# A change to a kernel

A Trainium2 kernel in raw Bass. Each change is traced through the code before it is run; then its result is given, and at the end why.

## The kernel

This version passes the check below. Parts that the changes do not touch are left out, as marked.

~~~python
import concourse.bass as bass
from concourse import mybir
from contextlib import ExitStack, contextmanager
F32 = mybir.dt.float32
F32R = mybir.dt.float32r
BF16 = mybir.dt.bfloat16
F16 = mybir.dt.float16
I32 = mybir.dt.int32
ALU = mybir.AluOpType
ACT = mybir.ActivationFunctionType
AXX = mybir.AxisListType.X
P = 128
EPS = 1e-5
MASKED = -1.0e30
class Chain:
    def __init__(self, engine, semaphore):
        self.engine, self.semaphore, self.base, self.n = engine, semaphore, 0, 0
    def start(self, base):
        self.base, self.n = base, 0
    def mark(self, instruction):
        self.n += 1
        instruction.then_inc(self.semaphore, 1)
        return self.base + self.n
    def wait(self, value):
        self.engine.wait_ge(self.semaphore, value)
    def step(self, instruction):
        self.wait(self.mark(instruction))
def moments(nc, ch, stats, mom):
    ch.mark(nc.vector.tensor_tensor(mom[:, 0, :], stats[:, :, 1], stats[:, :, 4], ALU.add))
    ch.mark(nc.vector.tensor_tensor(mom[:, 1, :], stats[:, :, 1], stats[:, :, 4], ALU.subtract))
    ch.step(nc.vector.tensor_tensor(mom[:, 2, :], stats[:, :, 2], stats[:, :, 5], ALU.add))
    ch.mark(nc.vector.tensor_scalar(mom[:, 0, :], mom[:, 0, :], 0.5, None, ALU.mult))
    ch.step(nc.vector.tensor_tensor(mom[:, 1, :], mom[:, 1, :], mom[:, 1, :], ALU.mult))
    ch.step(nc.vector.scalar_tensor_tensor(mom[:, 3, :], mom[:, 2, :], 4.0 / P, mom[:, 1, :], ALU.mult, ALU.add))
@contextmanager
def phase(nc):
    made = []
    def sem(name):
        made.append(nc.alloc_semaphore(name=name))
        return made[-1]
    with ExitStack() as ctx:
        yield ctx, sem
    nc.all_engine_barrier()
    nc.clear_and_free_semaphores(made)
    nc.all_engine_barrier()
class Shapes:
    def __init__(self, x, rel_pos, w1, gate_w):
        self.B, self.S, self.E = x.shape
# ... lines 49 to 53 left out
        self.TILES = self.B * self.QT
        self.N = self.B * self.S
        self.BODY = 8
        self.SLOT_TILES = -(-(2 * self.TILES + self.NE - 1) // self.BODY) * self.BODY
def build(nc, ins, out):
    s = Shapes(ins["L0_attn_a_x"], ins["L0_attn_a_rel_pos"], ins["L0_attn_a_w1"], ins["L0_ffn_gate_w"])
    assert s.E == P and s.QT == 2 and s.H == 16 and s.HD == 8 and s.NE == 8
    with ExitStack() as kept:
        xres = kept.enter_context(nc.sbuf_tensor("xres", [P, s.TILES, s.E], F32))
        ident = kept.enter_context(nc.sbuf_tensor("ident", [P, P], F32))
        identb = kept.enter_context(nc.sbuf_tensor("identb", [P, P], BF16))
        with ExitStack() as mem:
            attention(nc, mem, s, ins, xres, ident, identb)
        with ExitStack() as mem:
# ... lines 68 to 76 stand in the diff
        stored = ctx.enter_context(nc.semaphore("stored"))
        with nc.Block() as block:
            @block.sync
            def _(sp):
                sp.dma_start(out.rearrange("b (t p) e -> p (b t) e", p=P), xres[:]).then_inc(stored, 16)
                sp.wait_ge(stored, 16)
def attention(nc, ctx, s, ins, xres, ident, identb):
    H, HD, FF, B = s.H, s.HD, s.FF, s.B
    AUG = 64
    PAIRS = H // 2
    KROWS, XROWS = 6 * HD, 6 * HD + 2
    VW = 3 * (HD + 1)
    BK = 3 * P
    def sb(name, shape, dt=F32):
        return ctx.enter_context(nc.sbuf_tensor(name, shape, dt))
    def sem(name):
        return ctx.enter_context(nc.semaphore(name))
# ... lines 94 to 107 left out
    x_dram = ins["L0_attn_a_x"].rearrange("b (t p) e -> p (b t) e", p=P)
    with ExitStack() as c2:
        def sb2(name, shape, dt=F32):
            return c2.enter_context(nc.sbuf_tensor(name, shape, dt))
        def sem2(name):
            return c2.enter_context(nc.semaphore(name))
# ... lines 114 to 123 left out
        pw = [c2.enter_context(nc.psum_tensor(f"pw{i}", [P, 512], F32)) for i in range(4)]
        scratch = nc.dram_tensor("rel_padded", (H, 3 * P), F32, kind="Internal").ap()
        hankel = bass.AP(tensor=scratch.tensor, offset=0, ap=[[1, P], [3 * P, H], [1, 2 * P]])
# ... lines 127 to 134 left out
        def col(name):
            return ins[name].rearrange("(p a) -> p a", a=1)
        def row(name):
            t = ins[name]
            return bass.AP(tensor=t.tensor, offset=t.offset, ap=[[0, P], [1, t.shape[0]]])
        with nc.Block() as block:
            @block.sync
            def _(sp):
                sp.wait_ge(padded, 1)
                sp.dma_start(relpad[:, P - 1:P - 1 + s.S], ins["L0_attn_a_rel_pos"][:, 0:s.S]).then_inc(rel_in, 16)
# ... lines 145 to 148 left out
                for q in range(4):
                    n = s.TILES // 4
                    sp.dma_start(xres[:, q * n:(q + 1) * n, :], x_dram[:, q * n:(q + 1) * n, :]).then_inc(x_in, 16)
# ... lines 152 to 154 left out
            def _(act):
                loads = [
                    (wrow[:, 0:3, :], ins["L0_attn_a_in_proj_w"].rearrange("(c p) e -> p c e", p=P)),
                    (wrow[:, 3, :], ins["L0_attn_a_out_w"]),
                    (wrow[:, 4:8, :], ins["L0_attn_a_w1"].rearrange("(c p) e -> p c e", p=P)),
                    (w2row[:], ins["L0_attn_a_w2"]),
                    (gcol[:, 0:1], col("L0_attn_a_ln1_g")), (gcol[:, 1:2], col("L0_attn_a_ln1_b")),
                    (gcol[:, 2:3], col("L0_attn_a_ln2_g")), (gcol[:, 3:4], col("L0_attn_a_ln2_b")),
                    (inb[:], row("L0_attn_a_in_proj_b")), (outb[:], row("L0_attn_a_out_b")),
                    (b2[:], row("L0_attn_a_b2")),
                ] + [(b1ld[:, c:c + 1], ins["L0_attn_a_b1"][c * P:(c + 1) * P].rearrange("(p a) -> p a", a=1))
# ... lines 166 to 279 left out
    T_full, T_free, W_full, W_free = sem("T_full"), sem("T_free"), sem("W_full"), sem("W_free")
    scores_full, maxed_full, maxed_free = sem("scores_full"), sem("maxed_full"), sem("maxed_free")
    biased, exped, lowed, weighed = sem("scores_biased"), sem("exp_done"), sem("low_done"), sem("pv_done")
    O_free = sem("O_free")
    arg1_ready, rs1_ready, xn_ready, xlb_ready, xl_ready = (sem("arg1_ready"), sem("rs1_ready"), sem("xn_ready"),
                                                            sem("xlb_ready"), sem("xl_ready"))
    v_ready, vaug_ready = sem("v_ready"), sem("vaug_ready")
    aug_ready, max_ready = sem("aug_ready"), sem("max_ready")
    on_ready, y1_ready, arg2_ready, rs2_ready = sem("on_ready"), sem("y1_ready"), sem("arg2_ready"), sem("rs2_ready")
    xm_ready, ysum_ready, x_done = sem("xm_ready"), sem("ysum_ready"), sem("x_done")
    vchain, gchain = sem("attn_vector_steps"), sem("attn_gpsimd_steps")
# ... lines 291 to 294 left out
    def maximises(b):
        return not isinstance(b, int) or -1 <= b <= B - 2
# ... lines 297 to 317 left out
    def tile(b, t):
        return xres[:, bass.ds(2 * b + t, 1), :].rearrange("p a e -> p (a e)")
    with nc.Block() as block:
        @block.tensor
        def _(pe):
# ... lines 323 to 361 left out
            def scores_for_max(b, q, j):
# ... lines 363 to 376 left out
                for hh in range(2):
                    rows = slice(AUG * hh, AUG * hh + KROWS)
                    nc.tensor.matmul(r[:, hh, 0:2 * P], qT[rows, q, j, P:2 * P], kT[rows, q, j, :],
                                     start=False, stop=True, skip_group_check=True)
                for hh in range(2):
                    rows = slice(AUG * hh, AUG * hh + KROWS)
# ... lines 383 to 385 left out
            def scores(b, p, j):
# ... lines 387 to 391 left out
                for hh in range(2):
                    rows = slice(AUG * hh, AUG * hh + XROWS)
                    nc.tensor.matmul(r[:, hh, 0:2 * P], kT[rows, p, j, 0:P], qT[rows, p, j, :], start=True, stop=True)
                for hh in range(2):
                    rows = slice(AUG * hh, AUG * hh + XROWS)
# ... lines 397 to 497 left out
        def _(dve):
            ch = Chain(dve, vchain)
            def norm_stats(b, p):
# ... lines 501 to 505 left out
                nc.vector.tensor_scalar(arg[:, 1, :], mv[:, p, 3, :], 0.25 * (1.0 + EPS), EPS * EPS, ALU.mult, ALU.add).then_inc(arg1_ready, 1)
# ... lines 507 to 517 left out
            def take_qkv(b, p):
                if some(b + 1):
                    dve.wait_ge(vaug_ready, b + 1)
                for t, bank, full, free, u in ((0, bankT, T_full, T_free, useT), (1, bankW, W_full, W_free, useW)):
                    dve.wait_ge(full, u("project", b) + 1)
                    nc.vector.tensor_tensor(qkv[:, p, :, t, :], bank[:, 0:3 * s.E].rearrange("p (c e) -> p c e", c=3),
                                            bqkv[:].rearrange("p (c e) -> p c e", c=3), ALU.add).then_inc(free, 1)
                dve.wait_ge(W_free, useW("project", b) + 1)
                dve.wait_ge(T_free, useT("project", b) + 1)
                dve.sem_inc(v_ready, 1)
            def split(b, p, which):
                firsts, seconds, third = (((0, 1, 2), (3, 4), 5), ((0, 3, 5), (1, 4), 2))[which]
                x = heads(qkv[:, p, which, :, :])
                r = heads(rest[:, which, :, :])
                def slot(i):
                    return aug[:, p, which, :, :, i * HD:(i + 1) * HD].rearrange("p t h d -> p (t h) d")
                for i in firsts:
                    last = ch.mark(nc.vector.tensor_copy(slot(i), x))
                ch.wait(last)
                ch.step(nc.vector.tensor_tensor(r, x, slot(firsts[0]), ALU.subtract))
                for i in seconds:
                    last = ch.mark(nc.vector.tensor_copy(slot(i), r))
                ch.wait(last)
                nc.vector.tensor_tensor(slot(third), r, slot(seconds[1]), ALU.subtract).then_inc(aug_ready, 1)
# ... lines 542 to 545 left out
            def reduce_max(b, j):
                dve.wait_ge(maxed_full, 8 * b + j + 1)
                if j == 0 and some(b):
                    dve.wait_ge(max_ready, b)
                nc.vector.reduce_max(mx[:, 2 * j:2 * j + 2, :],
                                     max_banks[:, :, 0:BK].rearrange("p h (k c) -> p h k c", k=3), AXX).then_inc(maxed_free, 1)
# ... lines 552 to 563 left out
            def add_mask(b, j):
# ... lines 565 to 567 left out
                nc.vector.tensor_tensor(ebuf[:, j % 2, :, :], score_banks[:, :, 0:BK], bias32[:, 2 * j:2 * j + 2, :],
                                        ALU.add).then_inc(biased, 1)
# ... lines 570 to 581 left out
            def second_norm(b, p):
                dve.wait_ge(W_full, useW("att", b) + 1)
                dve.wait_ge(xlb_ready, b)
                ch.step(nc.vector.tensor_tensor(y1[:].rearrange("p t e -> p (t e)"), bankW[:, 0:2 * P],
                                                xlb[:, 1 - p, :, :].rearrange("p t e -> p (t e)"), ALU.add))
                dve.sem_inc(W_free, 1)
                dve.sem_inc(y1_ready, 1)
# ... lines 589 to 592 left out
                nc.vector.tensor_scalar(arg2[:], mv2[:, 3, :], 0.25, EPS, ALU.mult, ALU.add).then_inc(arg2_ready, 1)
# ... lines 594 to 599 left out
            def finish(b):
                dve.wait_ge(W_full, useW("down", b) + 1)
                dve.wait_ge(ysum_ready, b)
                nc.vector.tensor_tensor(tiles(b - 1).rearrange("p t e -> p (t e)"), bankW[:, 0:2 * P],
                                        ysum[:].rearrange("p t e -> p (t e)"), ALU.add).then_inc(x_done, 1)
                dve.wait_ge(x_done, b)
                dve.sem_inc(W_free, 1)
            def body(b, p):
# ... lines 608 to 613 stand in the diff
                        if j == 3:
                            second_norm(b, p)
                        if j == 4:
                            second_apply(b)
                    if attends(b) and j == 1:
                        normed_input(b, p)
                    if prepares(b):
                        if j == 1:
                            norm_stats(b, p)
                        if j == 2:
                            norm_apply(b, p)
                        if j == 5:
                            take_qkv(b, p)
# ... lines 627 to 634 stand in the diff
                    finish(b)
                if prepares(b):
                    take_T(b, p, 0)
                if maximises(b):
                    take_max_T(b, p)
                if prepares(b):
                    take_T(b, p, 1)
            dve.sem_inc(O_free, 1)
            dve.sem_inc(biased, 1)
# ... lines 644 to 646 left out
            with dve.Fori(0, (B - 4) // 2) as it:
# ... lines 648 to 653 left out
            ch.start((B - 4) * per + before)
            for b in (B - 3, B - 2, B - 1, B):
                body(b, b % 2)
        @block.scalar
        def _(act):
# ... lines 659 to 677 left out
            def body(b, p):
# ... lines 679 to 703 left out
                if maximises(b):
# ... lines 705 to 709 left out
            with act.Fori(0, (B - 4) // 2) as it:
                body(it * 2 + 1, 1)
                body(it * 2 + 2, 0)
            for b in (B - 3, B - 2, B - 1, B):
                body(b, b % 2)
        @block.gpsimd
        def _(pool):
# ... lines 717 to 753 left out
            def residuals(b):
                pool.wait_ge(y1_ready, b)
                nc.gpsimd.tensor_tensor(ysum[:].rearrange("p t e -> p (t e)"), y1[:].rearrange("p t e -> p (t e)"),
                                        xb2[:].rearrange("p t e -> p (t e)"), ALU.add).then_inc(ysum_ready, 1)
# ... lines 758 to 773 left out
            pool.sem_inc(lowed, 2)
# ... lines 775 to 785 left out
            for b in (B - 3, B - 2, B - 1, B):
                body(b, b % 2)
CH = 4
def expert_weights(nc, ctx, s, ins, ident):
    NE, EF, E = s.NE, s.EF, s.E
    NF = EF // P
    def sb(name, shape, dt=F32):
        return ctx.enter_context(nc.sbuf_tensor(name, shape, dt))
    w = {
# ... lines 795 to 798 left out
        "before": sb("before", [P, P]), "all": sb("all_ones", [P, P]),
        "slots": sb("iota_slots", [P, P], BF16), "ids": sb("token_ids", [P, s.TILES]),
        "tiles": sb("iota_tiles", [P, s.SLOT_TILES], BF16), "bits": sb("expert_bits", [1, s.BODY]), "tilesf": sb("iota_tiles_f", [P, s.SLOT_TILES]),
    }
    with ExitStack() as c2:
        def sb2(name, shape, dt=F32):
            return c2.enter_context(nc.sbuf_tensor(name, shape, dt))
        def sem2(name):
            return c2.enter_context(nc.semaphore(name))
# ... lines 808 to 812 left out
        bank = c2.enter_context(nc.psum_tensor("setup_bank", [P, 512], F32))
# ... lines 814 to 817 left out
        downb = ins["L0_ffn_down_b"]
        with nc.Block() as block:
            @block.sync
            def _(sp):
                sp.dma_start(rrow[:], ins["L0_ffn_router_w"]).then_inc(small, 16)
                sp.dma_start(braw[:, 0:EF], ins["L0_ffn_gate_b"]).then_inc(small, 16)
                sp.dma_start(braw[:, EF:2 * EF], ins["L0_ffn_up_b"]).then_inc(small, 16)
                sp.dma_start(raw[:, :, 0:EF], ins["L0_ffn_gate_w"].rearrange("e d f -> d e f")).then_inc(loaded, 16)
                sp.dma_start(raw[:, :, EF:2 * EF], ins["L0_ffn_up_w"].rearrange("e d f -> d e f")).then_inc(loaded, 16)
                sp.dma_start(w["downb"][:], bass.AP(tensor=downb.tensor, offset=downb.offset,
                                                    ap=[[0, P], [E, NE], [1, E]])).then_inc(loaded, 16)
                sp.dma_start(w["down"][:], ins["L0_ffn_down_w"].rearrange("e (c p) d -> p e c d", p=P)).then_inc(loaded, 16)
# ... lines 830 to 837 left out
            def _(pool):
# ... lines 839 to 841 left out
                nc.gpsimd.iota(w["ids"][:], pattern=[[P, s.TILES]], base=-s.N // 2, channel_multiplier=1,
# ... lines 843 to 857 left out
            def _(pe):
                pe.wait_ge(small, 48)
                nc.tensor.transpose(bank[:, 0:NE], rrow[:], ident[0:NE, 0:NE]).then_inc(full, 1)
            @block.vector
            def _(dve):
# ... lines 863 to 866 left out
                ch.step(nc.vector.tensor_tensor(brest[:], braw[:], bpart[:, 0, :], ALU.subtract))
                ch.step(nc.vector.tensor_copy(bpart[:, 1, :], brest[:]))
                nc.vector.tensor_tensor(bpart[:, 2, :], brest[:], bpart[:, 1, :], ALU.subtract).then_inc(parts, 1)
                dve.wait_ge(full, 1)
                nc.vector.tensor_copy(w["router"][:], bank[:, 0:NE])
                dve.wait_ge(loaded, 64)
                for e in range(NE):
                    ch.step(nc.vector.tensor_copy(w["hi"][:, e, :], raw[:, e, :]))
                    last = ch.mark(nc.vector.tensor_tensor(w["lo"][:, e, :], raw[:, e, :], w["hi"][:, e, :].bitcast(F32),
# ... lines 876 to 892 stand in the diff
    U = s.BODY
    G = 4
    assert ST % U == 0 and NE == 8
    with phase(nc) as (ctx, new_sem):
        def sb(name, shape, dt=F32):
            return ctx.enter_context(nc.sbuf_tensor(tag + name, shape, dt))
        def sem(name):
            return new_sem(tag + name)
        def pb(name):
            return [ctx.enter_context(nc.psum_tensor(f"{tag}{name}{i}", [P, 512], F32)) for i in range(2)]
        index = sb("index", [P, 2, G], I32)
# ... lines 904 to 910 left out
        arrived = [sem(f"rows_arrived{i}") for i in range(G)]
        stored = [sem(f"rows_stored{i}") for i in range(2)]
        xT_full, hi_done, lo_done, gu_full, silu_done, hid_done, hT_full, hT_done, y_full, y_done = (
            sem("xT_full"), sem("hi_done"), sem("lo_done"), sem("gu_full"), sem("silu_done"), sem("hid_done"),
            sem("hT_full"), sem("hT_done"), sem("y_full"), sem("y_done"))
        picked, turns = sem("index_picked"), sem("gather_turns")
        def experts_of(engine, body):
            word = engine.value_load(expert[0:1, bass.ds(body, 1)], min_val=0, max_val=NE ** U - 1)
            return [(word >> (3 * u)) & (NE - 1) for u in range(U)]
        with nc.Block() as block:
            @block.gpsimd
            def _(pool):
                def gather(i, u):
                    if u % G == 0:
                        if not isinstance(i, int):
                            pool.wait_ge(xT_full, i - G)
                        nc.gpsimd.tensor_copy(index[:, (u // G) % 2, :], token[:, bass.ds(i, G)]).then_inc(picked, 1)
                        if isinstance(i, int):
                            pool.wait_ge(picked, i // G + 1)
                        else:
                            pool.wait_ge(picked, pool_it[0] * (U // G) + u // G + 1)
                    if not isinstance(i, int) or i >= G:
                        pool.wait_ge(xT_full, i - G + 1)
                    pool.sem_inc(turns, 1)
                    pool.indirect_dma_start(
                        xg[:, u % G, :], None, normed_dram,
                        bass.IndirectOffsetOnAxis(ap=index[:, (u // G) % 2, u % G:u % G + 1], axis=0),
                    ).then_inc(arrived[u % G], 16)
                pool_it = [None]
                for u in range(U):
                    gather(u, u)
                with pool.Fori(1, ST // U) as it:
                    pool_it[0] = it
                    for u in range(U):
                        gather(it * U + u, u)
            @block.tensor
            def _(pe):
                def transpose_x(i, u, n):
                    pe.wait_ge(arrived[u % G], n)
                    if not isinstance(i, int) or i >= 2:
                        pe.wait_ge(lo_done, i - 1)
                    nc.tensor.transpose(bx[u % 2][:, 0:P], xg[:, u % G, :], ident[:]).then_inc(xT_full, 1)
                def gate_up(i, u, e):
                    if not isinstance(i, int) or i >= 2:
                        pe.wait_ge(hid_done, i - 1)
                    wh = w["hi"][:, bass.ds(e, 1), :].rearrange("p a f -> p (a f)")
                    wl = w["lo"][:, bass.ds(e, 1), :].rearrange("p a f -> p (a f)")
                    bias = w["bias"][:, bass.ds(e, 1), :].rearrange("p a f -> p (a f)")
# ... lines 959 to 964 left out
                def transpose_h(i, u):
                    pe.wait_ge(hid_done, i + 1)
                    if not isinstance(i, int) or i >= 2:
                        pe.wait_ge(hT_done, i - 1)
                    for f in range(NF):
                        last = nc.tensor.transpose(bh[u % 2][:, f * P:(f + 1) * P], hid[:, u % 4, f * P:(f + 1) * P], ident[:])
                    last.then_inc(hT_full, 1)
                def down(i, u, e):
                    pe.wait_ge(hT_done, i + 1)
                    if not isinstance(i, int) or i >= 2:
                        pe.wait_ge(y_done, i - 1)
                    for f in range(NF):
                        last = nc.tensor.matmul(by[u % 2][:, 0:E], hT[:, u % 2, f, :],
                                                w["down"][:, bass.ds(e, 1), f, :].rearrange("p a d -> p (a d)"),
# ... lines 979 to 993 left out
                with pe.Fori(1, ST // U) as it:
# ... lines 995 to 1004 left out
            def _(act):
                def high(i, u):
                    act.wait_ge(xT_full, i + 1)
                    if not isinstance(i, int) or i >= 2:
                        act.wait_ge(gu_full, i - 1)
                    nc.scalar.copy(xhi[:, u % 2, :], bx[u % 2][:, 0:P]).then_inc(hi_done, 1)
                def silu(i, u):
                    act.wait_ge(gu_full, i + 1)
                    if not isinstance(i, int) or i >= 2:
                        act.wait_ge(hid_done, i - 1)
                    nc.scalar.activation(act_[:, u % 2, :], bgu[u % 2][:, 0:EF], ACT.Silu).then_inc(silu_done, 1)
                def take_h(i, u):
                    act.wait_ge(hT_full, i + 1)
                    if not isinstance(i, int) or i >= 2:
                        act.wait_ge(y_full, i - 1)
                    nc.scalar.copy(hT[:, u % 2, :, :], bh[u % 2][:, 0:EF].rearrange("p (f q) -> p f q", f=NF)).then_inc(hT_done, 1)
                def steps(i, u):
                    if not isinstance(i, int) or i >= 3:
                        take_h(i - 3, (u - 3) % U)
                    high(i, u)
                    if not isinstance(i, int) or i >= 1:
# ... lines 1026 to 1028 left out
                with act.Fori(1, ST // U) as it:
# ... lines 1030 to 1036 left out
            def _(dve):
                def low(i, u):
                    dve.wait_ge(hi_done, i + 1)
                    if not isinstance(i, int) or i >= 2:
# ... lines 1041 to 1043 left out
                def hidden(i, u):
                    dve.wait_ge(silu_done, i + 1)
                    if not isinstance(i, int) or i >= 4:
                        dve.wait_ge(hT_full, i - 3)
                    nc.vector.tensor_tensor(hid[:, u % 4, :], bgu[u % 2][:, EF:2 * EF], act_[:, u % 2, :], ALU.mult).then_inc(hid_done, 1)
                def take_y(i, u, n, e):
# ... lines 1050 to 1052 left out
                    nc.vector.tensor_tensor(yo[:, u % 2, :], by[u % 2][:, 0:E],
                                            w["downb"][:, bass.ds(e, 1), :].rearrange("p a d -> p (a d)"), ALU.add).then_inc(y_done, 1)
                def steps(i, u, it, e):
                    low(i, u)
                    if not isinstance(i, int) or i >= 4:
                        k = (i - 4) if isinstance(i, int) else u - 4
                        n = 16 * (k // 2)
                        take_y(i - 4, (u - 4) % U, (n or None) if isinstance(i, int) else it * (16 * U // 2) + n, e[U + u - 4])
                    if not isinstance(i, int) or i >= 1:
# ... lines 1062 to 1065 left out
                with dve.Fori(1, ST // U) as it:
# ... lines 1067 to 1073 left out
                        hidden(ST - 1, U - 1)
            @block.sync
            def _(sp):
                def store(i, u):
                    sp.wait_ge(y_done, i + 1)
                    sp.dma_start(slot_dram[bass.ds(i * P, P), :], yo[:, u % 2, :]).then_inc(stored[u % 2], 16)
                with sp.Fori(0, ST // U) as it:
                    for u in range(U):
# ... lines 1082 to 1095 stand in the diff
            @block.gpsimd
            def _(pool):
                def gather(it, q, first):
                    base = it * U if isinstance(it, int) else it * U
                    if not first:
                        pool.wait_ge(added, (it - 1) * U)
                    nc.gpsimd.tensor_copy(index[:, q, :, :], slot[:, :, bass.ds(it * U, U)]).then_inc(picked, 1)
                    pool.wait_ge(picked, it + 1)
                    for u in range(U):
                        for k in range(2):
                            r = (2 * u + k)
                            if not (isinstance(it, int) and it == 0):
                                pool.wait_ge(added, (it - 1) * U + u + 1)
                            pool.sem_inc(turns, 1)
                            pool.indirect_dma_start(row[:, r, :], None, slot_dram,
                                                    bass.IndirectOffsetOnAxis(ap=index[:, q, k, u:u + 1], axis=0)
                                                    ).then_inc(arrived[r], 16)
                gather(0, 0, True)
                gather(1, 1, True)
                with pool.Fori(1, TILES // U // 2) as it:
                    gather(it * 2, 0, False)
                    gather(it * 2 + 1, 1, False)
            @block.vector
            def _(dve):
                with dve.Fori(0, TILES // U) as it:
                    for u in range(U):
                        x = xres[:, bass.ds(it * U + u, 1), :].rearrange("p a e -> p (a e)")
                        for k in range(2):
                            dve.wait_ge(arrived[2 * u + k], it * 16 + 16)
                            if k == 1:
                                dve.wait_ge(half, it * U + u + 1)
                            nc.vector.scalar_tensor_tensor(
                                x, row[:, 2 * u + k, :], share[:, k, bass.ds(it * U + u, 1)], x, ALU.mult, ALU.add
                            ).then_inc(added if k == 1 else half, 1)
                dve.wait_ge(added, TILES)
def route(nc, s, tag, xres, ident, w, share, slot, token, expert, normed_dram):
    NE, E, TILES, ST = s.NE, s.E, s.TILES, s.SLOT_TILES
    CHUNKS = TILES // CH
    with phase(nc) as (ctx, new_sem):
        def sb(name, shape, dt=F32):
            return ctx.enter_context(nc.sbuf_tensor(tag + name, shape, dt))
        def sem(name):
            return new_sem(tag + name)
        def pb(name, n=1):
            return [ctx.enter_context(nc.psum_tensor(f"{tag}{name}{i}", [P, 512], F32)) for i in range(n)]
# ... lines 1141 to 1147 left out
        logits = sb("logits", [P, TILES, NE])
        prob = sb("prob", [P, TILES, NE])
        tmp = sb("r_tmp", [P, TILES, NE])
        tmp2 = sb("r_tmp2", [P, TILES, NE])
        hot = [sb(f"hot{k}", [P, TILES, NE]) for k in range(2)]
        top = [sb(f"top{k}", [P, TILES]) for k in range(2)]
        first = sb("first", [P, TILES])
        den = sb("den", [P, TILES])
        member = sb("member", [P, NE, TILES])
        seen = sb("seen", [P, NE, TILES])
        unit = sb("r_unit", [P, NE * TILES])
# ... lines 1159 to 1161 left out
        tiles_i = sb("tiles_i", [P, NE], I32)
        tiles_f = sb("tiles_f", [P, NE])
        slot_f = sb("slot_f", [P, 2, TILES])
        part_i = sb("part_i", [P, 2, 2, TILES], I32)
        part_f = sb("part_f", [P, 2, 2, TILES])
# ... lines 1167 to 1174 left out
        ready, rooted, normed, x_full, x_taken, l_full, l_taken, half_set = (
            sem("r_arg_ready"), sem("r_rooted"), sem("r_normed"), sem("r_xT_full"), sem("r_xT_taken"),
            sem("r_logits_full"), sem("r_logits_taken"), sem("r_half_set"))
        shifted, exped, chain = sem("r_shifted"), sem("r_exped"), sem("r_vector_steps")
        row_out = [sem(f"r_rows_out{i}") for i in range(2)]
        counted, summed, hot_ready, hot_used, table_full = (sem("r_counted"), sem("r_summed"), sem("r_hot_ready"),
                                                            sem("r_hot_used"), sem("r_table_full"))
        assert 2 * P >= ST
        with nc.Block() as block:
            @block.vector
            def _(dve):
# ... lines 1186 to 1188 left out
                def head(c, q):
# ... lines 1190 to 1193 left out
                    nc.vector.tensor_scalar(arg[:, q, :], mv[:, q, 3, :], 0.25, EPS, ALU.mult, ALU.add).then_inc(ready, 1)
# ... lines 1195 to 1260 left out
                V.tensor_tensor(count[:], seen[:, :, TILES - 1], ends[:], ALU.subtract).then_inc(counted, 1)
# ... lines 1262 to 1291 left out
                dve.sem_inc(hot_used, 2)
                with dve.Fori(0, TILES // 4) as it:
                    for u in range(4):
                        for k in range(2):
# ... lines 1296 to 1298 left out
                            V.tensor_scalar(in_tile[:, n, :], w["slots"][:], part_f[:, 1, k, bass.ds(it * 4 + u, 1)], None,
                                            ALU.is_equal)
                            last = V.tensor_scalar(in_row[:, n, 0:ST], w["tiles"][:], part_f[:, 0, k, bass.ds(it * 4 + u, 1)],
                                                   w["ids"][:, bass.ds(it * 4 + u, 1)], ALU.is_equal, ALU.mult)
# ... lines 1303 to 1305 left out
                ch.step(V.tensor_scalar(token[:], bt[:, 0:ST], float(s.N // 2), None, ALU.add))
            @block.gpsimd
            def _(pool):
# ... lines 1309 to 1312 left out
                with pool.Fori(0, CHUNKS // 2) as it:
# ... lines 1314 to 1316 left out
            def _(sp):
                def store(c, q):
                    sp.wait_ge(normed, c + 1)
                    sp.dma_start(normed_dram.rearrange("(t p) e -> p t e", p=P)[:, bass.ds(c * CH, CH), :], xl[:, q, :, :]
                                 ).then_inc(row_out[q], 16)
                with sp.Fori(0, CHUNKS // 2) as it:
# ... lines 1323 to 1327 left out
            def _(pe):
                def transposes(c, q):
                    pe.wait_ge(normed, c + 1)
                    if not isinstance(c, int) or c >= 2:
                        pe.wait_ge(x_taken, c - 1)
                    for t in range(CH):
                        last = nc.tensor.transpose(bx[q][:, t * P:(t + 1) * P], xl[:, q, t, :], ident[:])
                    last.then_inc(x_full, 1)
                def router(c, q):
                    pe.wait_ge(x_taken, c + 1)
                    if not isinstance(c, int) or c >= 2:
# ... lines 1339 to 1349 left out
                with pe.Fori(2, CHUNKS // 2) as it:
# ... lines 1351 to 1357 left out
                nc.tensor.matmul(bc[:, 0:NE], w["before"][:], count[:], start=True, stop=True)
                nc.tensor.matmul(bc[:, NE:2 * NE], w["all"][:], count[:], start=True, stop=True).then_inc(summed, 1)
                def place_four(n, first, final):
                    for q in range(4):
                        last = nc.tensor.matmul(bt[:, 0:2 * P], in_tile[:, 4 * n + q, :], in_row[:, 4 * n + q, :],
                                                start=(first and q == 0), stop=(final and q == 3), skip_group_check=True)
# ... lines 1364 to 1368 left out
                with pe.Fori(1, TILES // 4 - 1) as it:
# ... lines 1370 to 1372 left out
                pe.wait_ge(hot_ready, TILES // 2 - 1)
                place_four(0, False, False).then_inc(hot_used, 1)
                pe.wait_ge(hot_ready, TILES // 2)
                place_four(1, False, True).then_inc(table_full, 1)
            @block.scalar
            def _(act):
                def chunk(c, q):
                    act.wait_ge(x_full, c + 1)
                    nc.scalar.copy(xT[:, q, :], bx[q][:]).then_inc(x_taken, 1)
                chunk(0, 0)
                chunk(1, 1)
                with act.Fori(1, CHUNKS // 2) as it:
                    act.wait_ge(l_full, it * 2 - 1)
                    chunk(it * 2, 0)
                    act.wait_ge(l_full, it * 2)
# ... lines 1388 to 1400 stand in the diff
        half = sb("z_half", [P, 2])
        stats, mv = sb("z_stats", [P, 2, 2, 6]), sb("z_mv", [P, 2, 4, 2])
        arg, rs = sb("z_arg", [P, 2, 2]), sb("z_rs", [P, 2, 2])
        xl = sb("z_xl", [P, 2, 2, E])
        xT = sb("z_xT", [P, 2, 2 * P])
        keep, z, sg = sb("z_keep", [P, 2, S]), sb("z_gate", [P, 2, S]), sb("z_sig", [P, 2, S])
        relu, val, hs = sb("z_relu", [P, S]), sb("z_val", [P, S]), sb("z_h", [P, 2, S])
        stats2, mv2 = sb("z_stats2", [P, 2, 2, 6]), sb("z_mv2", [P, 2, 4, 2])
        arg2, rs2 = sb("z_arg2", [P, 2, 2]), sb("z_rs2", [P, 2, 2])
        nh, base = sb("z_nh", [P, 2, E]), sb("z_base", [P, 2, 2, E])
        bx = [ctx.enter_context(nc.psum_tensor(f"zx{i}", [P, 512], F32)) for i in range(2)]
        bk = [ctx.enter_context(nc.psum_tensor(f"zk{i}", [P, 512], F32)) for i in range(2)]
        bh = [ctx.enter_context(nc.psum_tensor(f"zh{i}", [P, 512], F32)) for i in range(2)]
        loaded, setup = sem("z_loaded"), sem("z_setup")
        ready, rooted, normed, x_full, x_taken, k_full = (sem("z_arg_ready"), sem("z_rooted"), sem("z_normed"),
                                                          sem("z_xT_full"), sem("z_xT_taken"), sem("z_k_full"))
        gates, scanned, h_full, ready2, rooted2, based, done = (sem("z_gates"), sem("z_scanned"), sem("z_h_full"),
                                                                sem("z_arg2_ready"), sem("z_rooted2"), sem("z_based"), sem("z_done"))
        chain, gchain = sem("z_vector_steps"), sem("z_gpsimd_steps")
        def col(name):
            return ins[name].rearrange("(p a) -> p a", a=1)
        def row(name):
            t = ins[name]
            return bass.AP(tensor=t.tensor, offset=t.offset, ap=[[0, P], [1, E]])
        with nc.Block() as block:
            @block.sync
            def _(sp):
                for dst, src in ((wz[:], ins["L0_attn_b_Wz"]), (wh[:], ins["L0_attn_b_Wh"]), (cols[:, 0:1], col("L0_attn_b_bz")),
                                 (cols[:, 1:2], col("L0_attn_b_bh")), (gamma[:, 0, :], row("L0_attn_b_gamma")),
                                 (gamma[:, 1, :], row("L0_attn_b_gamma")), (beta[:, 0, :], row("L0_attn_b_beta")),
                                 (beta[:, 1, :], row("L0_attn_b_beta"))):
# ... lines 1432 to 1437 left out
                nc.vector.memset(half[:], -0.5).then_inc(setup, 1)
        def tile(b, t):
            return xres[:, bass.ds(2 * b + t, 1), :].rearrange("p a e -> p (a e)")
        def tiles(b):
            return xres[:, bass.ds(2 * b, 2), :].rearrange("p t e -> p (t e)")
        def flat(t):
            return t.rearrange("p t e -> p (t e)")
        with nc.Block() as block:
# ... lines 1446 to 1452 stand in the diff
                    moments(nc, ch, stats[:, q], mv[:, q])
                    nc.vector.tensor_scalar(arg[:, q, :], mv[:, q, 3, :], 0.25, EPS, ALU.mult, ALU.add).then_inc(ready, 1)
                    dve.wait_ge(rooted, b + 1)
                    if not (isinstance(b, int) and b < 2):
                        dve.wait_ge(based, b - 1)
                    for t in range(2):
                        last = nc.vector.tensor_scalar(xl[:, q, t, :], tile(b, t), mv[:, q, 0, t:t + 1], rs[:, q, t:t + 1],
                                                       ALU.subtract, ALU.mult)
                    last.then_inc(normed, 1)
                def scan(b, q):
                    dve.wait_ge(gates, b + 1)
                    ch.step(nc.vector.tensor_scalar(relu[:], bk[q][:, S:2 * S], cols[:, 1:2], 0.0, ALU.add, ALU.max))
                    ch.step(nc.vector.scalar_tensor_tensor(relu[:], sg[:, q, :], 0.5, relu[:], ALU.min, ALU.add))
                    ch.step(nc.vector.tensor_tensor(val[:], z[:, q, :], relu[:], ALU.mult))
                    if not (isinstance(b, int) and b < 2):
                        dve.wait_ge(h_full, b - 1)
                    nc.vector.tensor_tensor_scan(hs[:, q, :], keep[:, q, :], val[:], 0.0, ALU.mult, ALU.add).then_inc(scanned, 1)
                def norm(b, q):
# ... lines 1471 to 1475 left out
                    nc.vector.tensor_scalar(arg2[:, q, :], mv2[:, q, 3, :], 0.25, EPS, ALU.mult, ALU.add).then_inc(ready2, 1)
                def finish(b, q):
# ... lines 1478 to 1484 left out
                    nc.vector.tensor_tensor(tiles(b), flat(nh[:]), flat(base[:, q, :, :]), ALU.add).then_inc(done, 1)
# ... lines 1486 to 1500 left out
                with dve.Fori(1, B // 2 - 1) as it:
# ... lines 1502 to 1504 left out
                ch.start((B // 2 - 1) * (2 * (HEAD + SCAN + NORM + FIN)) + before)
                norm(B - 2, 0)
                scan(B - 1, 1)
                finish(B - 2, 0)
                norm(B - 1, 1)
                finish(B - 1, 1)
                dve.wait_ge(done, B)
            @block.gpsimd
            def _(pool):
                ch = Chain(pool, gchain)
                def first(b, q):
                    pool.wait_ge(ready, b + 1)
                    nc.gpsimd.tensor_tensor(rs[:, q, :], arg[:, q, :], half[:], ALU.pow).then_inc(rooted, 1)
                def second(b, q):
                    pool.wait_ge(normed, b + 1)
                    if not (isinstance(b, int) and b < 2):
                        pool.wait_ge(done, b - 1)
                    ch.step(nc.gpsimd.tensor_tensor(flat(base[:, q, :, :]), flat(xl[:, q, :, :]), tiles(b), ALU.add))
                    pool.wait_ge(x_full, b + 1)
                    nc.gpsimd.tensor_tensor(base[:, q, :, :], base[:, q, :, :], beta[:], ALU.add).then_inc(based, 1)
# ... lines 1525 to 1543 stand in the diff
            def _(pe):
                def gates_of(b, q):
                    pe.wait_ge(normed, b + 1)
                    for t in range(2):
                        last = nc.tensor.transpose(bx[q][:, t * P:(t + 1) * P], xl[:, q, t, :], ident[:])
                    last.then_inc(x_full, 1)
                    pe.wait_ge(x_taken, b + 1)
                    if not (isinstance(b, int) and b < 2):
                        pe.wait_ge(scanned, b - 1)
                    nc.tensor.matmul(bk[q][:, 0:S], wz[:], xT[:, q, :], start=True, stop=True)
                    nc.tensor.matmul(bk[q][:, S:2 * S], wh[:], xT[:, q, :], start=True, stop=True).then_inc(k_full, 1)
                def back(b, q):
                    pe.wait_ge(scanned, b + 1)
                    if not (isinstance(b, int) and b < 2):
                        pe.wait_ge(done, b - 1)
                    for t in range(2):
                        last = nc.tensor.transpose(bh[q][:, t * P:(t + 1) * P], hs[:, q, t * P:(t + 1) * P], ident[:])
# ... lines 1561 to 1565 left out
                with pe.Fori(1, B // 2) as it:
# ... lines 1567 to 1572 left out
            def _(act):
                def chunk(b, q):
                    act.wait_ge(x_full, b + 1)
                    if not (isinstance(b, int) and b < 2):
# ... lines 1577 to 1584 left out
                with act.Fori(1, B // 2) as it:
# ... lines 1586 to 1608 left out
~~~

## The check

Each version is built for the chip and then run in the instruction-level simulator with its race detector on. The run must end, and the outputs must be finite and agree with the reference within bounds. A version can fail by a data race, a semaphore race, a deadlock, NaN or inf, wrong values, a read of memory that it has not written, or a refusal by the build. The simulator fills memory that was never written with NaN and refuses most reads of bytes that still belong to an earlier tile.

## Change 1, to the kernel above

~~~diff
--- before.py
+++ after.py
@@ -68,9 +68,12 @@
             experts = expert_weights(nc, mem, s, ins, ident)
             normed_dram = nc.dram_tensor("normed_rows", (s.N, s.E), F32, kind="Internal").ap()
             slot_dram = nc.dram_tensor("slot_rows", (s.SLOT_TILES * P, s.E), F32, kind="Internal").ap()
-            mixture(nc, s, "first_", xres, ident, experts, normed_dram, slot_dram)
-            recurrence(nc, s, ins, xres, ident)
-            mixture(nc, s, "second_", xres, ident, experts, normed_dram, slot_dram)
+            with ExitStack() as routes:
+                share, slot = mixture(nc, routes, s, "first_", xres, ident, experts, normed_dram, slot_dram)
+                recurrence(nc, s, ins, xres, ident, share, slot, slot_dram)
+            with ExitStack() as routes:
+                share, slot = mixture(nc, routes, s, "second_", xres, ident, experts, normed_dram, slot_dram)
+                combine(nc, s, xres, share, slot, slot_dram)
         store(nc, s, out, xres)
 def store(nc, s, out, xres):
     with ExitStack() as ctx:
@@ -608,6 +611,8 @@
                 for j in range(PAIRS):
                     if attends(b):
                         add_mask(b, j)
+                    if maximises(b):
+                        reduce_max(b + 1, j)
                     if outputs(b):
                         if j == 0:
                             normalise(b - 1)
@@ -627,8 +632,6 @@
                             split(b, p, 0)
                         if j == 6:
                             split(b, p, 1)
-                    if maximises(b):
-                        reduce_max(b + 1, j)
                 if maximises(b):
                     take_max(b + 1, 1 - p)
                 if outputs(b):
@@ -876,17 +879,17 @@
                                                            ALU.subtract))
                 ch.wait(last)
     return w
-def mixture(nc, s, tag, xres, ident, w, normed_dram, slot_dram):
+def mixture(nc, kept, s, tag, xres, ident, w, normed_dram, slot_dram):
+    share = kept.enter_context(nc.sbuf_tensor(tag + "share", [P, 2, s.TILES], F32))
+    slot = kept.enter_context(nc.sbuf_tensor(tag + "slot", [P, 2, s.TILES], I32))
     with ExitStack() as ctx:
         def sb(name, shape, dt=F32):
             return ctx.enter_context(nc.sbuf_tensor(tag + name, shape, dt))
-        share = sb("share", [P, 2, s.TILES])
-        slot = sb("slot", [P, 2, s.TILES], I32)
         token = sb("token", [P, s.SLOT_TILES], I32)
         expert = sb("expert", [1, s.SLOT_TILES // s.BODY], I32)
         route(nc, s, tag, xres, ident, w, share, slot, token, expert, normed_dram)
         run_experts(nc, s, tag, ident, w, token, expert, normed_dram, slot_dram)
-        combine(nc, s, tag, xres, share, slot, slot_dram)
+    return share, slot
 def run_experts(nc, s, tag, ident, w, token, expert, normed_dram, slot_dram):
     NE, EF, E, ST = s.NE, s.EF, s.E, s.SLOT_TILES
     NF = EF // P
@@ -1082,14 +1085,14 @@
                         store(it * U + u, u)
                 for i in range(2):
                     sp.wait_ge(stored[i], 16 * ST // 2)
-def combine(nc, s, tag, xres, share, slot, slot_dram):
+def combine(nc, s, xres, share, slot, slot_dram):
     E, TILES = s.E, s.TILES
     U = 4
     with phase(nc) as (ctx, new_sem):
         def sem(name):
-            return new_sem(tag + name)
-        index = ctx.enter_context(nc.sbuf_tensor(tag + "c_index", [P, 2, 2, U], I32))
-        row = ctx.enter_context(nc.sbuf_tensor(tag + "c_row", [P, 2 * U, E], F32))
+            return new_sem(name)
+        index = ctx.enter_context(nc.sbuf_tensor("c_index", [P, 2, 2, U], I32))
+        row = ctx.enter_context(nc.sbuf_tensor("c_row", [P, 2 * U, E], F32))
         arrived = [sem(f"c_arrived{i}") for i in range(2 * U)]
         picked, turns, added, half = sem("c_picked"), sem("c_turns"), sem("c_added"), sem("c_half")
         with nc.Block() as block:
@@ -1388,13 +1391,15 @@
                     chunk(it * 2 + 1, 1)
                 act.wait_ge(shifted, 1)
                 nc.scalar.activation(prob[:], logits[:], ACT.Exp).then_inc(exped, 1)
-def recurrence(nc, s, ins, xres, ident):
+def recurrence(nc, s, ins, xres, ident, share, slot, slot_dram):
     E, B, S = s.E, s.B, s.S
-    with ExitStack() as ctx:
+    with phase(nc) as (ctx, sem):
         def sb(name, shape, dt=F32):
             return ctx.enter_context(nc.sbuf_tensor(name, shape, dt))
-        def sem(name):
-            return ctx.enter_context(nc.semaphore(name))
+        index = sb("z_index", [P, 2, 2, 2], I32)
+        rows = sb("z_rows", [P, 2, 2, 2, E])
+        arrived = [sem(f"z_arrived{i}") for i in range(8)]
+        picked, turns, first_added, added = sem("z_picked"), sem("z_turns"), sem("z_first_added"), sem("z_added")
         wz, wh = sb("wz", [P, E]), sb("wh", [P, E])
         cols = sb("z_cols", [P, 3])
         gamma, beta = sb("gamma", [P, 2, E]), sb("beta", [P, 2, E])
@@ -1446,7 +1451,19 @@
             @block.vector
             def _(dve):
                 ch = Chain(dve, chain)
+                def combine_rows(b, q):
+                    for k in range(2):
+                        for t in range(2):
+                            n = b if isinstance(b, int) else b - q
+                            dve.wait_ge(arrived[4 * q + 2 * t + k], n * 8 + 16)
+                            if k == 1:
+                                dve.wait_ge(first_added, b * 2 + t + 1)
+                            nc.vector.scalar_tensor_tensor(
+                                tile(b, t), rows[:, q, t, k, :], share[:, k, bass.ds(b * 2 + t, 1)], tile(b, t), ALU.mult, ALU.add
+                            ).then_inc((first_added, added)[k], 1)
+                    dve.wait_ge(added, b * 2 + 2)
                 def head(b, q):
+                    combine_rows(b, q)
                     for t in range(2):
                         last = ch.mark(nc.vector.bn_stats(stats[:, q, t, :], tile(b, t)))
                     ch.wait(last)
@@ -1525,19 +1542,44 @@
                 def third(b, q):
                     pool.wait_ge(ready2, b + 1)
                     nc.gpsimd.tensor_tensor(rs2[:, q, :], arg2[:, q, :], half[:], ALU.pow).then_inc(rooted2, 1)
+                def gather(b, q):
+                    if not (isinstance(b, int) and b < 2):
+                        pool.wait_ge(added, b * 2 - 2)
+                    pool.sem_inc(turns, 1)
+                    nc.gpsimd.tensor_copy(index[:, q, :, :], slot[:, :, bass.ds(b * 2, 2)]).then_inc(picked, 1)
+                    pool.wait_ge(picked, b + 1)
+                    pool.sem_inc(turns, 1)
+                    for t in range(2):
+                        for k in range(2):
+                            pool.indirect_dma_start(rows[:, q, t, k, :], None, slot_dram,
+                                                    bass.IndirectOffsetOnAxis(ap=index[:, q, k, t:t + 1], axis=0)
+                                                    ).then_inc(arrived[4 * q + 2 * t + k], 16)
+                gather(0, 0)
+                gather(1, 1)
                 first(0, 0)
+                gather(2, 0)
                 first(1, 1)
                 second(0, 0)
+                gather(3, 1)
                 second(1, 1)
-                with pool.Fori(0, B // 2 - 1) as it:
+                with pool.Fori(0, B // 2 - 2) as it:
                     ch.start(it * 2 + 2)
                     b = it * 2
                     third(b, 0)
                     first(b + 2, 0)
                     second(b + 2, 0)
+                    gather(b + 4, 0)
                     third(b + 1, 1)
                     first(b + 3, 1)
                     second(b + 3, 1)
+                    gather(b + 5, 1)
+                ch.start(B - 2)
+                third(B - 4, 0)
+                first(B - 2, 0)
+                second(B - 2, 0)
+                third(B - 3, 1)
+                first(B - 1, 1)
+                second(B - 1, 1)
                 third(B - 2, 0)
                 third(B - 1, 1)
             @block.tensor
~~~

### Trace

1. The hunks in order, contents only.
 - build: `mixture` now returns `share, slot`, kept in `routes`. `recurrence` takes them plus `slot_dram`. `combine` runs only after the second mixture.
 - attention, vector body: `reduce_max(b + 1, j)` moves from the end of step j to just after `add_mask(b, j)`.
 - mixture: `share` [P,2,TILES] F32 and `slot` [P,2,TILES] I32 move to the `kept` stack.
 - combine: the `tag` prefix is dropped from names.
 - recurrence head: `phase` replaces the plain stack. New are `z_index` [P,2,2,2] I32, `z_rows` [P,2,2,2,E] F32, eight `arrived`, and `picked, turns, first_added, added`.
 - recurrence vector: `combine_rows(b, q)` is the first thing `head` does.
 - recurrence gpsimd: `gather(b, q)` is added to prologue and loop. The loop is one trip shorter and one trip is peeled after it.

2. Lifetimes of `share` and `slot`. They are written in `route`, under `tag + "share"` and `tag + "slot"`, and entered on `routes`, which closes after `recurrence` or `combine`. `route` runs under `phase`, which ends in `nc.all_engine_barrier()`, so the writes precede any new reader. `run_experts` ends its stores with `sp.wait_ge(stored[i], 16 * ST // 2)`, so `slot_dram` has landed before the first gather. The tensors new in recurrence are z_rows 8*128*4 = 4096 bytes and z_index 32 bytes per partition, and `share` and `slot` now stay live through it as well; the expert weights' sizes are partly left out, so no total is formed.

3. Names. Could `c_index` or `c_arrived0` be made twice? `combine` is now called once, after the second mixture. The tagged names `first_share` and `second_share` stay distinct, and `recurrence` runs once.

4. Moved `reduce_max`. It waits `maxed_full` at 8*b' + j + 1 and, for j == 0, `max_ready`. It writes `mx[:, 2*j:2*j+2]`, read by `take_max(b + 1, 1 - p)` after the j loop, as before. It makes no `ch` mark, so the chain numbers do not shift. Vector steps now behind it at each j are `normalise`, `second_norm`, `second_apply`, `normed_input`, `norm_stats`, `take_qkv` and `split`. A cycle would need the tensor engine to wait on one of those before `scores_for_max` of the same j; the tensor engine's body is left out, so this stays open and is not guessed at.

5. Gather on Pool, buffer safety. `gather(2, 0)` first waits `added` >= 2*2-2 = 2. `added` rises once per tile at k == 1, so 2 means that both tiles of b=0 are combined. The DVE had waited for all four `arrived[0..3]` before that, so `z_index[:, 0]` and `z_rows[:, 0]` have no DMA in flight when overwritten. The index copy increments `picked`, and `pool.wait_ge(picked, b + 1)` is 3 for b=2, the third copy. The indirect DMA is issued from GpSimd, the engine that the Trainium skill's DMA page gives for indirect transfers. `rows` slices are [P,E] from DRAM, like the old `row[:, r, :]`.

6. Counts on `arrived`. Each gather of parity q gives each of its four semaphores 16. After gather of b, `arrived[4q+2t+k]` totals 16*(b//2 + 1), which for b = 2m+q is 16m+16 = 8*(b-q)+16. The wait is `dve.wait_ge(arrived[4 * q + 2 * t + k], n * 8 + 16)` with `n = b if isinstance(b, int) else b - q`.
 - Loop values: b=2m gives n=2m, wait 16m+16; b=2m+1 gives n=2m, wait 16m+16. Both match.
 - Integer b=0: n=0, wait 16. Matches.
 - Integer b=1, q=1: n=1, wait 24. The total after `gather(1, 1)` is 16. The subtraction of q is skipped for Python integers.

7. Does anything raise `arrived[4]` past 16 before that wait? The next gather of parity 1 is `gather(3, 1)`, which takes it towards 32. It begins with `pool.wait_ge(added, b * 2 - 2)`, that is `added` >= 4. `added` holds 2 after `combine_rows(0, 0)`. The third increment comes from `combine_rows(1, 1)` with t=0, k=1, and that lies after the wait of 24 at t=0, k=0. So the DVE needs `gather(3, 1)`, and `gather(3, 1)` needs the DVE. No other instruction raises `arrived[4]` before that wait.

8. Is b=1 really passed as an integer to `head`? The vector prologue is in left-out lines. The printed guards `isinstance(b, int) and b < 2` in `head`, the Pool's `first(0, 0)`, `first(1, 1)`, and `with dve.Fori(1, B // 2 - 1)` all point to batches 0 and 1 being static ahead of the loop. A register b=1 would also make the guard in `head` wait `based` at b-1 = 0, and the dynamic loop starts at it=1. With static b=1 the integer branch is the one taken.

9. Where the Pool stands. Program order is gather(0), gather(1), first(0), gather(2), first(1), second(0), gather(3). `first(1, 1)` waits `ready` >= 2, which comes from `head(1)` after `combine_rows(1, 1)`. So the Pool stops already at `first(1, 1)`, before reaching `gather(3, 1)`. The cycle is closed twice.

10. Remaining places, briefly. Loop trips it = 0 to B//2-3 gather up to b+5 = B-1, and every batch is gathered once. Chain: two marks in the prologue, two per trip, so after B//2-2 trips the base is B-2, equal to `ch.start(B - 2)`. `combine_rows` ends in `dve.wait_ge(added, b * 2 + 2)`, which orders the x writes before `bn_stats`. Between k=0 and k=1, `first_added` >= 2b+t+1 orders the two updates of the same tile. The Pool's `second` reads `tiles(b)` only after `normed`, later than `added`. No race is found among these accesses.

11. Weighing. The buffers, indices, chain bases and lifetimes hold. The count at batch 1 does not: 24 is asked of a semaphore that can hold only 16 until the waiter itself moves on. It does not depend on schedule. An attention stall from step 4, were there one, would be of the same kind and earlier. The forecast is that the vector engine stops in the recurrence at batch 1, with Pool waiting on `ready`, and the run never ends.

Verdict before the run: it deadlocks (chance of passing: 4 in 100).

### Result

The version deadlocked.

~~~text
DeadlockException: Deadlock detected!
simulate(): machine quiescent with 33 timeline(s) still parked — deadlock:
  core 0 I-6861: parked on SemWait { wait: SyncWait { sync_type: semaphore, id: 155, ant_name: Some("z_arrived4"), wait_mode: sem_ge_imm, wait_value: Some(24), wait_reg: None }, receive_overhead_ns: 7 }
  core 0 I-7405: parked on SemWait { wait: SyncWait { sync_type: semaphore, id: 165, ant_name: Some("z_arg_ready"), wait_mode: sem_ge_imm, wait_value: Some(2), wait_reg: None }, receive_overhead_ns: 35 }
  core 0 I-7573: parked on SemWait { wait: SyncWait { sync_type: semaphore, id: 167, ant_name: Some("z_normed"), wait_mode: sem_ge_imm, wait_value: Some(2), wait_reg: None }, receive_overhead_ns: 29 }
[cut]
~~~

## Trying a fix

Steps 6, 7 and 9 hold: `z_arrived4` is parked at 24, and `z_arg_ready` at 2 is Pool's `first(1, 1)`. The message is cut there. The repair must subtract `q` from static batches too; raising the increments instead would break the loop's right counts.

~~~diff
--- before.py
+++ after.py
@@ -1455,5 +1455,5 @@
                     for k in range(2):
                         for t in range(2):
-                            n = b if isinstance(b, int) else b - q
+                            n = b - q
                             dve.wait_ge(arrived[4 * q + 2 * t + k], n * 8 + 16)
                             if k == 1:
~~~

Batch 1 now waits for 16, which `gather(1, 1)` alone supplies; any static or loop batch waits for 8*(b-q)+16, its own gather's total. Register batches keep their old expression. The remaining risk is a fault that the early stop hid: the vector loop's left-out calls, the peeled Pool trip or a race in later batches. Attention evidently ran through, and steps 5 and 10 found the rest sound, so a pass is likely. Chance of passing: 88 in 100.

The patched version passed the check.

The printed message goes one line further than the try says: it also shows a wait on `z_normed` at 2, which fits the tensor engine's `gates_of(1, 1)` and follows from the same stop. The run confirms that the vector engine no longer stops at batch 1 and shows no fault left in the patched version in the simulator; the patched version was not run on a chip. The patch cures the fault: it corrects a count, adds no order and gives up neither an overlap nor a part of the change. The subtraction could equally stand in the `dve.wait_ge` line itself.

## Why change 1 failed

A wait for a gather may ask only for what the gathers on its own semaphore (in the recurrence, those of its own parity) can have raised before the waiter moves on. The rule is the code's own arithmetic. The Trainium skill's DMA page says that a software-generated DMA's 16 engines each post one increment, so a chip would park on the same count too (not run).

Before the change, `combine` stood alone and its vector loop had one form of the wait, `it * 16 + 16`, with `it` counting the loop's trips, so no static batch had a count of its own.

The trace in hindsight. The forecast of the deadlock was right. Steps 6, 7 and 9 decided it and hold. Step 4's list of vector steps behind the moved `reduce_max` leaves out `norm_apply`, which changes nothing here.

Step 8 inferred the static call from guards because the vector prologue is left out. The immediate wait value of 24 settles that.

Step 4 left the moved `reduce_max` open on left-out tensor lines. The failing run got past attention to the recurrence, and the patched version keeps the move and passed, so no hang came from there in the simulator. The trace named no second fault, and the run of the patched version showed none.

To carry over. When a wait value is computed differently for Python integers and loop registers, evaluate both forms at each static batch, odd parity included, and compare with the increments that can have arrived before the waiter moves on.
